# A change to a kernel

A Trainium2 kernel in Tile for eight cores. Each change is traced through the code before it is run; then its result is given, and at the end why.

## The inputs

From the reference program:

~~~python
kernel_name = 'mk_seq_postln_d1_jaxref_r8_c23313'
_drawn_inputs = setup_float32
def setup_float32(seed: int=0):
    np.random.seed(seed)
    _w = jnp.asarray
    def _L0_attn_setup():
        import math
        import jax, jax.numpy as jnp
        import numpy as np
        B, C, D = (4, 256, 128)
        DQ = DV = 64
        H = 16
        key = jax.random.key(0)
        kx, kq, kk, kv, kw = jax.random.split(key, 5)
        x = jax.random.normal(kx, (B, C, D), dtype=jnp.float32)
        Q = jax.random.normal(kq, (DQ, D, H), dtype=jnp.float32) / math.sqrt(D)
        K = jax.random.normal(kk, (DQ, D, H), dtype=jnp.float32) / math.sqrt(D)
        V = jax.random.normal(kv, (DV, D, H), dtype=jnp.float32) / math.sqrt(D)
        W = jax.random.normal(kw, (D, DV, H), dtype=jnp.float32) / math.sqrt(DV)
        return {'x': x, 'Q': Q, 'K': K, 'V': V, 'W': W}
    _L0_attn_in = _L0_attn_setup()
    def _L0_ffn_setup():
        import jax, jax.numpy as jnp
        import numpy as np
        B, T, C, H, E, K = (4, 128, 128, 512, 8, 2)
        key = jax.random.key(0)
        ks = jax.random.split(key, 5)
        scale = 0.02
        return {'x': jax.random.normal(ks[0], (B, T, C), dtype=jnp.float32), 'Wg': jax.random.normal(ks[1], (C, E), dtype=jnp.float32) * scale, 'W1': jax.random.normal(ks[2], (E, C, H), dtype=jnp.float32) * scale, 'W3': jax.random.normal(ks[3], (E, C, H), dtype=jnp.float32) * scale, 'W2': jax.random.normal(ks[4], (E, H, C), dtype=jnp.float32) * scale}
    _L0_ffn_in = _L0_ffn_setup()
    _d = {'L0_attn_x': _L0_attn_in['x'], 'L0_attn_Q': _L0_attn_in['Q'], 'L0_attn_K': _L0_attn_in['K'], 'L0_attn_V': _L0_attn_in['V'], 'L0_attn_W': _L0_attn_in['W'], 'L0_ffn_Wg': _L0_ffn_in['Wg'], 'L0_ffn_W1': _L0_ffn_in['W1'], 'L0_ffn_W3': _L0_ffn_in['W3'], 'L0_ffn_W2': _L0_ffn_in['W2']}
    _x0 = _d['L0_attn_x']
    _d['L0_attn_x'] = jax.random.normal(jax.random.fold_in(jax.random.key(0), 1), (32, 256, 128), dtype=_x0.dtype)
    del _x0
    return _d
def setup_float32(seed=0):
    import zlib
    import numpy as np
    out = dict(_drawn_inputs(seed))
    spreads = {}
    factors = {'L0_attn_Q': 8.0,
     'L0_attn_K': 8.0,
     'L0_ffn_Wg': 7.786,
     'L0_ffn_W1': 6.866,
     'L0_ffn_W3': 6.826,
     'L0_ffn_W2': 6.834}
    for name, (base, spread) in spreads.items():
        noise = np.random.default_rng([zlib.crc32(name.encode()), seed]).standard_normal(out[name].shape)
        drawn = base * np.exp(spread * noise) if base else spread * noise
        out[name] = jnp.asarray(drawn.astype(out[name].dtype))
    for name, factor in factors.items():
        out[name] = (out[name] * factor).astype(out[name].dtype)
    return out
def setup_inputs():
    return {k: jnp.asarray(v).astype(jnp.bfloat16) for k, v in setup_float32(0).items()}
~~~

## The kernel

This version passes the check below.

~~~python
from contextlib import ExitStack
import concourse.bass as bass
import concourse.tile as tile
from concourse import mybir
from concourse.kernels.custom_comms.operand import get_peer_info
from concourse.libnrt import PhysicalAddress, logical_to_physical_core_id
BF = mybir.dt.bfloat16
F16 = mybir.dt.float16
F32 = mybir.dt.float32
ACT = mybir.ActivationFunctionType
ALU = mybir.AluOpType
AX = mybir.AxisListType
H = 16
C = 104
def input_shard_spec():
    return {"L0_attn_x": (("core_a", "core_b", "hbm"), None, None)}
def kernel(tc, ins, outs):
    nc = tc.nc
    x_d, Q_d, K_d, V_d, W_d = (ins["L0_attn_" + k] for k in ("x", "Q", "K", "V", "W"))
    Wg_d, W1_d, W3_d, W2_d = (ins["L0_ffn_" + k] for k in ("Wg", "W1", "W3", "W2"))
    out_d = outs[0]
    with (
        tc.sbuf_pool(name="c", bufs=1) as cp,
        tc.sbuf_pool(name="w", bufs=3) as wp,
        tc.tile_pool(name="d", bufs=1, space=bass.MemoryType.DRAM) as dp,
        tc.psum_pool(name="ps", bufs=8) as ps,
        ExitStack() as stack,
    ):
        xtm = cp.tile([128, 8, 128], BF, name="xtm")
        xv = x_d[:, :, :].flatten_outer_dims().rearrange("(n p) d -> p n d", p=128)
        nc.sync.dma_start(out=xtm[:, 0:4], in_=xv[:, 0:4])
        qk = cp.tile([128, 2048], BF, name="qk")
        nc.sync.dma_start(out=qk[0:64, :], in_=Q_d[:, :, :].rearrange("q d h -> q (d h)"))
        nc.scalar.dma_start(out=qk[64:128, :], in_=K_d[:, :, :].rearrange("q d h -> q (d h)"))
        vn = cp.tile([64, 2048], BF, name="vn")
        nc.scalar.dma_start(out=vn[:], in_=V_d[:, :, :].rearrange("q d h -> q (d h)"))
        nc.sync.dma_start(out=xtm[:, 4:8], in_=xv[:, 4:8])
        wn = cp.tile([128, 1024], BF, name="wn")
        nc.sync.dma_start(out=wn[:], in_=W_d[:, :, :].rearrange("d v h -> d (v h)"))
        wg = cp.tile([128, 8], BF, name="wg")
        nc.sync.dma_start(out=wg[:], in_=Wg_d[:, :])
        w1 = cp.tile([128, 8, 512], BF, name="w1")
        w3 = cp.tile([128, 8, 512], BF, name="w3")
        w2 = cp.tile([128, 8, 4, 128], BF, name="w2")
        nc.sync.dma_start(out=w1[:], in_=W1_d[:, :, :].rearrange("e c h -> c e h"))
        nc.sync.dma_start(out=w3[:], in_=W3_d[:, :, :].rearrange("e c h -> c e h"))
        nc.sync.dma_start(out=w2[:], in_=W2_d[:, :, :].rearrange("e (j p) c -> p e j c", p=128))
        idf = cp.tile([128, 128], F32, name="idf")
        nc.gpsimd.memset(idf[:], 0.0)
        ident = nc.gpsimd.affine_select(out=idf[:], in_=idf[:], pattern=[[-1, 128]], compare_op=ALU.not_equal,
                                        fill=1.0, base=0, channel_multiplier=1)
        idb = cp.tile([128, 128], BF, name="idb")
        idh = cp.tile([128, 128], F16, name="idh")
        nc.vector.tensor_copy(idb[:], idf[:])
        nc.vector.tensor_copy(idh[:], idf[:])
        id16 = cp.tile([128, 128], BF, name="id16")
        nc.vector.tensor_scalar(id16[:], idf[:], 16.0, None, op0=ALU.mult)
        nhalf = cp.tile([128, 4], F32, name="nhalf")
        nc.vector.memset(nhalf[:], -0.5)
        every = [cp.tile([128, n, 7, 256], BF, name="every%d" % i) for i, n in enumerate((2, 1, 1))]
        for t in (every[0][:, 0], every[0][:, 1], every[1][:, 0], every[2][:, 0]):
            m = nc.gpsimd.memset(t.bitcast(F32), 0.0)
            tc.add_manual_dep(m.ins, ident.ins.name,
                              mybir.DependencyInfo(mybir.DependencyClass.NoSync, mybir.DependencyReason.DATA),
                              reason="the identity comes first")
        xT = cp.tile([128, 1024], BF, name="xT")
        qkw = cp.tile([128, 2, H, 64], BF, name="qkw")
        vw = cp.tile([128, H, 64], BF, name="vw")
        ww = cp.tile([128, 8, 128], BF, name="ww")
        wnp = cp.tile([128, H, 64], BF, name="wnp")
        def W_warm(n):
            pt = ps.tile([128, 128], F32, tag="s", name="pt")
            for _ in range(n):
                nc.tensor.matmul(pt[:], lhsT=idb[:], rhs=idb[:], start=True, stop=True)
        def W_x(hf):
            pt = ps.tile([128, 4, 128], BF, tag="s", name="pt")
            for t in range(4):
                nc.tensor.transpose(pt[:, t, :], xtm[:, 4 * hf + t, :], idb[:])
            nc.vector.tensor_copy(xT[:, 512 * hf:512 * hf + 512], pt[:].rearrange("p a b -> p (a b)"))
        def W_qk(h, n):
            qkv = qk[:].rearrange("p (d h) -> p h d", h=H)
            pt = ps.tile([128, n, 2, 64], BF, tag="s", name="pt")
            for i in range(n):
                nc.tensor.transpose(pt[:, i].rearrange("p a b -> p (a b)"), qkv[:, h + i, :], idb[:])
            nc.vector.tensor_copy(qkw[:, 0, h:h + n, :], pt[:, :, 0, :])
            nc.scalar.copy(qkw[:, 1, h:h + n, :], pt[:, :, 1, :])
        def W_v():
            vnv = vn[:].rearrange("p (d h) -> p h d", h=H)
            pt = ps.tile([128, 16, 64], BF, tag="s", name="pt")
            for i in range(16):
                nc.tensor.transpose(pt[:, i, :], vnv[:, i, :], idb[0:64, 0:64])
            nc.vector.tensor_copy(vw[:, 0:8, :], pt[:, 0:8, :])
            nc.any.tensor_copy(vw[:, 8:16, :], pt[:, 8:16, :])
        def W_wp(i):
            nc.gpsimd.tensor_copy(wnp[:, 4 * i:4 * i + 4, :], wn[:].rearrange("p (v h) -> p h v", h=H)[:, 4 * i:4 * i + 4, :])
        sel = cp.tile([128, 2, 2, 128], F16, name="sel")
        def W_sel(t):
            nc.gpsimd.memset(sel[:, t], 0.0)
            for n in range(2):
                nc.gpsimd.affine_select(out=sel[:, t, n], in_=sel[:, t, n], pattern=[[2, 128]],
                                        compare_op=ALU.not_equal, fill=1.0, base=n - 128 * t, channel_multiplier=-1)
        def W_w():
            pt = ps.tile([128, 8, 128], BF, tag="s", name="pt")
            for i in range(8):
                nc.tensor.transpose(pt[:, i, :], wnp[:, 2 * i:2 * i + 2, :].rearrange("p a b -> p (a b)"), idb[:])
            nc.any.tensor_copy(ww[:], pt[:])
        outv = out_d[:, :, :].rearrange("(r b) (p n) d -> p b r (n d)", p=128, b=4)
        outsb = cp.tile([128, 8, 128], BF, name="outsb")
        rl = cp.tile([128, 8, H], F32, name="rl")
        rk_all = cp.tile([128, 4, 2, 8], F16, name="rk_all")
        rs_all = cp.tile([128, 8], F32, name="rs_all")
        bad = cp.tile([128, 1], mybir.dt.int32, name="bad")
        flag = cp.tile([128, 32], BF, name="flag")
        def iota(shape, pattern, base, mult, dt, name):
            t = cp.tile([128] + shape, dt, name=name)
            nc.gpsimd.iota(t[:], pattern, base=base, channel_multiplier=mult, allow_small_or_imprecise_dtypes=True)
            return t
        i8 = iota([8], [[1, 8]], 0, 0, F32, "i8")
        ic = iota([C, 8], [[1, C], [0, 8]], 1, 0, F16, "ic")
        cmask = cp.tile([128, 128], F32, name="cmask")
        nc.gpsimd.memset(cmask[:], 0.0)
        nc.gpsimd.affine_select(out=cmask[:], in_=cmask[:], pattern=[[-1, 128]], compare_op=ALU.is_ge, fill=-3e38,
                                base=0, channel_multiplier=1)
        tri = cp.tile([128, 128], BF, name="tri")
        nc.gpsimd.memset(tri[:], 1.0)
        nc.gpsimd.affine_select(out=tri[:], in_=tri[:], pattern=[[1, 128]], compare_op=ALU.is_gt, fill=0.0, base=0,
                                channel_multiplier=-1)
        ones = cp.tile([128, 128], BF, name="ones")
        nc.vector.memset(ones[:], 1.0)
        again = dp.tile([128, 4, 7, 256], BF, name="again")
        flags = cp.tile([128, 8, 32], BF, name="flags")
        nc.gpsimd.memset(flags[:], 0.0)
        cc = stack.enter_context(tc.collective(replica_groups=[list(range(8))], shared_outs=[t[:] for t in every] + [flags[:], again[:]],
                                               sems=6))
        def gather(bs, sems, every):
            for arm in tc.SwitchCoreId([mybir.EngineType.Pool], n=256):
                rank = arm.logical % 8
                base = arm.logical - rank
                pas = [PhysicalAddress.from_phys(logical_to_physical_core_id(base + r, arm.node_id_4), node_id=arm.node_id_4)
                       for r in range(8)]
                assert pas[rank].phys == arm.pa.phys
                if rank == 0:
                    tot = sum(bin(get_peer_info(pas[r], pas[0]).peer_dma_mask).count("1") for r in range(1, 8))
                    cc.wait_entry_barrier(synchronizes=[every[:]])
                    cc.wait_inc(cc.sems[sems], tot * len(bs), acquire=[every[:]])
                else:
                    pi = get_peer_info(arm.pa, pas[0])
                    if every is again:
                        for b in bs:
                            nc.gpsimd.dma_start(
                                out=again[:, b], in_=outsb[:, 2 * b:2 * b + 2, :].rearrange("p a b -> p (a b)")
                                .unsqueeze(1).to_broadcast([128, 7, 256]))
                    for b in bs:
                        cc.remote_dma(every[:, b - bs[0], rank - 1, :], outsb[:, 2 * b:2 * b + 2, :].rearrange("p a b -> p (a b)"),
                                      remote_sem=cc.sems[sems], pid=pi.peer_pid,
                                      routing_id=pi.peer_routing_id, dma_engine_mask=pi.peer_dma_mask)
            for b in bs:
                nc.scalar.dma_start(out=outv[:, b, 0], in_=outsb[:, 2 * b:2 * b + 2, :].rearrange("p a b -> p (a b)"))
                nc.sync.dma_start(out=outv[:, b, 1:8], in_=every[:, b - bs[0]])
        groups = [[]]
        def phase(inst):
            groups[-1].append(inst)
            if len(groups) > 1:
                for p in groups[-2]:
                    tc.add_manual_dep(inst.ins, p.ins.name,
                                      mybir.DependencyInfo(mybir.DependencyClass.NoSync, mybir.DependencyReason.DATA),
                                      reason="keep the activation table")
        tiny = cp.tile([128, 1], F32, name="tiny")
        nc.vector.memset(tiny[:], 0.0)
        def new_phase(func):
            groups.append([])
            phase(nc.scalar.activation(tiny[:], tiny[:], func))
        epst = cp.tile([128, 1], F32, name="epst")
        nc.vector.memset(epst[:], 1e-5)
        def layernorm_last(r, dst):
            st = wp.tile([128, 2, 6], F32, tag="st", name="st")
            mv = wp.tile([128, 2, 2], F32, tag="mv", name="mv")
            rs = wp.tile([128, 2], F32, tag="rs", name="rs")
            for i in range(2):
                nc.vector.bn_stats(st[:, i, :], r[:, i, :])
                nc.vector.bn_aggr(mv[:, i, :], st[:, i, :])
            nc.scalar.activation(rs[:], mv[:, :, 1], ACT.Abs_reciprocal_sqrt, bias=epst[:])
            for i in range(2):
                nc.vector.tensor_scalar(dst[:, i, :], r[:, i, :], mv[:, i, 0:1], rs[:, i:i + 1],
                                        op0=ALU.subtract, op1=ALU.mult)
        def layernorm(r, dst, n, eps, rs=None):
            st = wp.tile([128, n, 6], F32, tag="st", name="st")
            mv = wp.tile([128, n, 2], F32, tag="mv", name="mv")
            for i in range(n):
                nc.vector.bn_stats(st[:, i, :], r[:, i, :])
            for i in range(n):
                nc.vector.bn_aggr(mv[:, i, :], st[:, i, :])
            if rs is None:
                rs = wp.tile([128, n], F32, tag="rs", name="rs")
            nc.vector.tensor_scalar(rs[:, 0:n], mv[:, :, 1], eps, None, op0=ALU.add)
            nc.gpsimd.tensor_tensor(rs[:, 0:n], rs[:, 0:n], nhalf[:, 0:n], op=ALU.pow)
            for i in range(n):
                nc.vector.tensor_scalar(dst[:, i, :], r[:, i, :], mv[:, i, 0:1], rs[:, i:i + 1],
                                        op0=ALU.subtract, op1=ALU.mult)
        qkTs, vs = {}, {}
        def start_half(hf):
            qkTs[hf] = wp.tile([128, 2, 8, 512], F16, tag="qkT", name="qkT", bufs=2)
            vs[hf] = wp.tile([128, 4, H, 65], F16, tag="v", name="v", bufs=2)
            nc.gpsimd.memset(vs[hf][:, :, :, 64:65], 1.0)
        def P_qk(hf, p, w):
            pj = ps.tile([128, 512], F32, tag="s", name="pj")
            nc.tensor.matmul(pj[:], lhsT=qkw[:, w, 2 * p:2 * p + 2, :].rearrange("p a b -> p (a b)"),
                             rhs=xT[:, 512 * hf:512 * hf + 512], start=True, stop=True)
            nc.any.tensor_copy(qkTs[hf][:, w, p, :], pj[:])
        def P_v(hf, t, g):
            pj = ps.tile([128, 8, 64], F32, tag="s", name="pj")
            nc.tensor.matmul(pj[:].rearrange("p a b -> p (a b)"),
                             lhsT=xT[:, 512 * hf + 128 * t:512 * hf + 128 * t + 128],
                             rhs=vw[:, 8 * g:8 * g + 8, :].rearrange("p a b -> p (a b)"),
                             start=True, stop=True)
            nc.any.tensor_copy(vs[hf][:, t, 8 * g:8 * g + 8, 0:64], pj[:])
        D = {}
        def S(b, p):
            d = D.setdefault(b, {})
            if p == 0:
                d["y"] = wp.tile([128, 2, H, 64], F16, tag="y", name="y", bufs=2)
            qkT = qkTs[b // 2]
            o = 256 * (b % 2)
            s = [ps.tile([128, 512], F32, tag="s", name="s") for _ in range(2)]
            for j in range(2):
                q = qkT[64 * j:64 * j + 64, 0, p, :]
                k = qkT[64 * j:64 * j + 64, 1, p, :]
                nc.tensor.matmul(s[j][:, 0:256], lhsT=k[:, o:o + 128], rhs=q[:, o:o + 256], start=True, stop=True)
                nc.tensor.matmul(s[j][:, 256:384], lhsT=k[:, o + 128:o + 256], rhs=q[:, o + 128:o + 256],
                                 start=True, stop=True)
            e = wp.tile([128, 2, 3, 128], BF, tag="e", name="e", bufs=6)
            for j in range(2):
                phase(nc.scalar.activation(e[:, j].rearrange("p b c -> p (b c)"), s[j][:, 0:384], ACT.Exp,
                                           scale=0.5 / 64))
            nc.gpsimd.affine_select(out=e[:, :, 0:3:2, :], in_=e[:, :, 0:3:2, :],
                                    pattern=[[0, 2], [0, 2], [1, 128]], compare_op=ALU.is_ge,
                                    fill=0.0, base=0, channel_multiplier=-1)
            d["e", p] = e
        def V(b, p):
            d = D[b]
            e, v, vt = d["e", p], vs[b // 2], 2 * (b % 2)
            yp = ps.tile([128, 2, 2, 65], F32, tag="s", name="yp")
            for j in range(2):
                hh = 2 * p + j
                nc.tensor.matmul(yp[:, 0, j, :], lhsT=e[:, j, 0, :], rhs=v[:, vt, hh, :], start=True, stop=True)
                nc.tensor.matmul(yp[:, 1, j, :], lhsT=e[:, j, 1, :], rhs=v[:, vt, hh, :], start=True, stop=False)
                nc.tensor.matmul(yp[:, 1, j, :], lhsT=e[:, j, 2, :], rhs=v[:, vt + 1, hh, :],
                                 start=False, stop=True)
            rr = rl[:, 2 * b:2 * b + 2, 2 * p:2 * p + 2]
            nc.vector.reciprocal(rr, yp[:, :, :, 64])
            nc.vector.tensor_tensor(d["y"][:, :, 2 * p:2 * p + 2, :], yp[:, :, :, 0:64],
                                    rr.unsqueeze(3).to_broadcast([128, 2, 2, 64]), op=ALU.mult)
        def T(b, qt):
            pt = ps.tile([128, 8, 128], F16, tag="s", name="pty")
            for p in range(8):
                nc.tensor.transpose(pt[:, p, :],
                                    D[b]["y"][:, qt, 2 * p:2 * p + 2, :].rearrange("p a b -> p (a b)"), idh[:])
            D[b]["yT", qt] = wp.tile([128, 8, 128], F16, tag="yT", name="yT", bufs=2)
            if b == 3:
                nc.scalar.copy(D[b]["yT", qt][:], pt[:])
            else:
                nc.vector.tensor_copy(D[b]["yT", qt][:], pt[:])
        def Z(b, qt):
            if qt == 0:
                D[b]["r1"] = ps.tile([128, 2, 128], F32, tag="s", name="r1")
            r1 = D[b]["r1"]
            nc.tensor.matmul(r1[:, qt, :], lhsT=id16[:], rhs=xtm[:, 2 * b + qt, :], start=True, stop=False)
            for p in range(8):
                nc.tensor.matmul(r1[:, qt, :], lhsT=D[b]["yT", qt][:, p, :], rhs=ww[:, p, :], start=False,
                                 stop=(p == 7))
            if qt == 1:
                D[b]["x1"] = wp.tile([128, 2, 128], F16, tag="x1", name="x1", bufs=4)
                with tc.high_priority():
                    layernorm(r1, D[b]["x1"], 2, 256e-5, rs_all[:, 2 * b:2 * b + 2])
        def R1(b):
            with tc.high_priority():
                R1_(b)
        def R1_(b):
            d = D[b]
            d["x1T"] = wp.tile([128, 2, 128], F16, tag="x1T", name="x1T", bufs=2)
            pt = ps.tile([128, 2, 128], F16, tag="s", name="ptx")
            for t in range(2):
                nc.tensor.transpose(pt[:, t, :], d["x1"][:, t, :], idh[:])
            nc.vector.tensor_copy(d["x1T"][:], pt[:])
        def R2(b):
            with tc.high_priority():
                R2_(b)
        def R2_(b):
            d = D[b]
            lg = ps.tile([128, 2, 8], F32, tag="s", name="lg")
            for t in range(2):
                nc.tensor.matmul(lg[:, t, :], lhsT=d["x1T"][:, t, :], rhs=wg[:], start=True, stop=True)
            m8 = wp.tile([128, 2, 8], F32, tag="m8", name="m8")
            ix = wp.tile([128, 2, 8], mybir.dt.uint32, tag="ix", name="ix")
            for t in range(2):
                nc.vector.max_with_indices(m8[:, t, :], ix[:, t, :], lg[:, t, :])
            oh = wp.tile([128, 2, 2, 8], F32, tag="oh", name="oh")
            nc.vector.tensor_tensor(oh[:], i8[:].unsqueeze(1).unsqueeze(1).to_broadcast([128, 2, 2, 8]),
                                    ix[:, :, 0:2].unsqueeze(3).to_broadcast([128, 2, 2, 8]), op=ALU.is_equal)
            mk = wp.tile([128, 2, 8], BF, tag="mk", name="mk")
            nc.vector.tensor_tensor(mk[:], oh[:, :, 0, :], oh[:, :, 1, :], op=ALU.add)
            d["mk"], d["m8"], d["oh"] = mk, m8, oh
        def R3(b):
            with tc.high_priority():
                R3_(b)
        def R3_(b):
            d = D[b]
            mk = d["mk"]
            cu = ps.tile([128, 2, 8], F32, tag="s", name="cu")
            nc.tensor.matmul(cu[:, 0, :], lhsT=tri[:], rhs=mk[:, 0, :], start=True, stop=True)
            nc.tensor.matmul(cu[:, 1, :], lhsT=tri[:], rhs=mk[:, 1, :], start=True, stop=False)
            nc.tensor.matmul(cu[:, 1, :], lhsT=ones[:], rhs=mk[:, 0, :], start=False, stop=True)
            rk = rk_all[:, b]
            nc.vector.scalar_tensor_tensor(rk, cu[:], 1.0, mk[:], op0=ALU.add, op1=ALU.mult)
            pm = wp.tile([128, 2, C, 8], F16, tag="pm", name="pm", bufs=2)
            for t in range(2):
                nc.vector.tensor_tensor(pm[:, t], ic[:], rk[:, t:t + 1, :].to_broadcast([128, C, 8]),
                                        op=ALU.is_equal)
            d["pm"] = pm
        def R4(b):
            with tc.high_priority():
                R4_(b)
        def R4_(b):
            d = D[b]
            m8, oh, pm = d["m8"], d["oh"], d["pm"]
            df = wp.tile([128, 2, 1], F32, tag="df", name="df")
            nc.vector.tensor_tensor(df[:], m8[:, :, 0:1], m8[:, :, 1:2], op=ALU.subtract)
            nc.scalar.activation(df[:], df[:], ACT.Tanh, scale=0.5)
            gg = wp.tile([128, 2, 2], F32, tag="gg", name="gg")
            nc.vector.tensor_scalar(gg[:, :, 0:1], df[:], 0.5, 0.5, op0=ALU.mult, op1=ALU.add)
            nc.vector.tensor_scalar(gg[:, :, 1:2], df[:], -0.5, 0.5, op0=ALU.mult, op1=ALU.add)
            og = wp.tile([128, 2, 2, 8], F32, tag="og", name="og")
            nc.vector.tensor_tensor(og[:].rearrange("p a b c -> p (a b) c"),
                                    oh[:].rearrange("p a b c -> p (a b) c"),
                                    gg[:].rearrange("p a b -> p (a b)").unsqueeze(2).to_broadcast([128, 4, 8]),
                                    op=ALU.mult)
            cb = wp.tile([128, 2, 8], F16, tag="cb", name="cb", bufs=2)
            nc.vector.tensor_tensor(cb[:], og[:, :, 0, :], og[:, :, 1, :], op=ALU.add)
            d["cb"] = cb
        def R5(b, k):
            d = D[b]
            t, e = k // 4, 2 * (k % 4)
            if k == 0:
                d["pg"] = wp.tile([128, 2, 8, C], F16, tag="pg", name="pg", bufs=2)
            nc.gpsimd.tensor_tensor(d["pg"][:, t, e:e + 2], d["pm"][:, t, :, e:e + 2].rearrange("p c e -> p e c"),
                                    d["cb"][:, t, e:e + 2].unsqueeze(2).to_broadcast([128, 2, C]), op=ALU.mult)
        def X(b):
            d = D[b]
            d["xgT"] = wp.tile([128, 8, C], F16, tag="xgT", name="xgT", bufs=3)
            d["eos"] = wp.tile([C, 8, 128], BF, tag="eos", name="eos", bufs=3)
            for g in range(2):
                xp = ps.tile([128, 4 * C], F32, tag="s", name="xp")
                for t in range(2):
                    nc.tensor.matmul(xp[:], lhsT=d["x1"][:, t, :],
                                     rhs=d["pm"][:, t, C // 2 * g:C // 2 * g + C // 2, :].rearrange("p a b -> p (a b)"),
                                     start=(t == 0), stop=(t == 1))
                nc.any.tensor_copy(d["xgT"][:, :, C // 2 * g:C // 2 * g + C // 2],
                                   xp[:].rearrange("p (c e) -> p e c", e=8))
        def Hs(b, e):
            d = D[b]
            hp = [ps.tile([128, 4 * C], F32, tag="s", name="hp") for _ in range(2)]
            for i, w in enumerate((w1, w3)):
                for j in range(4):
                    nc.tensor.matmul(hp[i][:, C * j:C * j + C], lhsT=w[:, e, 128 * j:128 * j + 128],
                                     rhs=d["xgT"][:, e, :], start=True, stop=True)
            sl = wp.tile([128, 4 * C], BF, tag="sl", name="sl")
            phase(nc.scalar.activation(sl[:], hp[0][:], ACT.Silu))
            hid = wp.tile([128, 4 * C], BF, tag="hid", name="hid", bufs=4)
            nc.vector.tensor_tensor(hid[:], sl[:], hp[1][:], op=ALU.mult)
            d["hid", e] = hid
        def E(b, e):
            d = D[b]
            if e % 4 == 0 or (b == 3 and e == 7):
                d["eo"] = ps.tile([C, 4, 128], F32, tag="s", name="eo")
            for j in range(4):
                nc.tensor.matmul(d["eo"][:, e % 4, :], lhsT=d["hid", e][:, C * j:C * j + C], rhs=w2[:, e, j, :],
                                 start=(j == 0), stop=(j == 3))
            if b == 3 and e == 6:
                with tc.high_priority():
                    nc.vector.tensor_copy(d["eos"][:, 4:7, :], d["eo"][:, 0:3, :])
            elif b == 3 and e == 7:
                with tc.high_priority():
                    nc.vector.tensor_copy(d["eos"][:, 7, :], d["eo"][:, 3, :])
            elif e % 4 == 3:
                nc.any.tensor_copy(d["eos"][:, e - 3:e + 1, :], d["eo"][:])
        def M(b, t):
            d = D[b]
            if t == 0:
                d["mg"] = wp.tile([C, 2, 8, 128], F16, tag="mg", name="mg", bufs=2)
            pt = ps.tile([C, 8, 128], F16, tag="s", name="ptg")
            for e in range(8):
                nc.tensor.transpose(pt[:, e, :], d["pg"][:, t, e, :], idh[:])
            nc.any.tensor_copy(d["mg"][:, :, :, 64 * t:64 * t + 64], pt[:].rearrange("c e (q n) -> c n e q", n=2))
        def Cm(b, part):
            d = D[b]
            if part == 0:
                d["cm"] = ps.tile([128, 2, 128], F32, tag="s", name="cm")
            cm = d["cm"]
            for t in range(2):
                for k in range(2 if part == 0 else 0):
                    nc.tensor.matmul(cm[:, t, :], lhsT=sel[:, k, t, :], rhs=d["x1"][:, k, :],
                                     start=(t == 0 and k == 0), stop=False, skip_group_check=True)
                for e in ((0, 1, 2, 3), (4, 5, 6, 7), (4, 5, 6), (7,))[part]:
                    nc.tensor.matmul(cm[:, t, :], lhsT=d["mg"][:, t, e, :], rhs=d["eos"][:, e, :],
                                     start=False, stop=(t == 1 and e == 7), skip_group_check=True)
            if part == 1:
                with tc.high_priority():
                    layernorm(cm, outsb[:, 2 * b:2 * b + 2, :], 2, 1e-5)
            if part == 3:
                layernorm_last(cm, outsb[:, 2 * b:2 * b + 2, :])
        def pipeline(first, items, second, extra, lag=2):
            n = len(items)
            for i in range(n + lag):
                if i < n:
                    first(*items[i])
                for f in extra.get(i, []):
                    f()
                if i >= lag:
                    second(*items[i - lag])
        def L(f, *a):
            return lambda: f(*a)
        def join(*ds):
            out = {}
            for d in ds:
                for k, v in d.items():
                    out.setdefault(k, []).extend(v)
            return out
        def spread(fs, n):
            return {i: fs[len(fs) * i // n:len(fs) * (i + 1) // n] for i in range(n)}
        def pairs(bs):
            return [(b, p) for b in bs for p in range(8)]
        def check():
            n = 8 * H
            fl = cp.tile([128, n + 8 + 64], BF, name="fl")
            lo = cp.tile([128, n], F32, name="lo")
            rlv = rl[:].rearrange("p a b -> p (a b)")
            nc.vector.tensor_scalar(lo[:], rlv, 1e-30, None, op0=ALU.is_ge)
            nc.vector.scalar_tensor_tensor(fl[:, 0:n], rlv, 1e30, lo[:], op0=ALU.is_le, op1=ALU.mult)
            nc.vector.tensor_scalar(fl[:, n:n + 8], rs_all[:], 1e-15, None, op0=ALU.is_ge)
            nc.vector.tensor_scalar(fl[:, n + 8:], rk_all[:].rearrange("p a b c -> p (a b c)"), float(C), None,
                                    op0=ALU.is_le)
            tot = cp.tile([128, 1], BF, name="tot")
            with nc.allow_low_precision("counts to 200, exact in bf16"):
                nc.vector.tensor_reduce(tot[:], fl[:], axis=AX.X, op=ALU.add)
            pa = ps.tile([128, 512], F32, tag="s", name="pa")
            pb = ps.tile([128, 512], F32, tag="s", name="pb")
            for t in (pa, pb):
                nc.tensor.matmul(t[:, 511:512], lhsT=ones[:], rhs=tot[:], start=True, stop=True)
            D["psum"] = pa, pb
            nc.vector.tensor_scalar(flag[:], pa[:, 511:512].to_broadcast([128, 32]), 128 * (n + 72) - 0.5, None,
                                    op0=ALU.is_lt)
        def share():
            cc.remote_dma_broadcast_einops(flags[:], flag[:], remote_sem=cc.sems[4], repeat="R p f -> S p R f")
            cc.wait_inc(cc.sems[4], 16, acquire=[flags[:]])
            nc.vector.tensor_reduce(bad[:], flags[:, :, 0], axis=AX.X, op=ALU.max)
        def safe(b, pa, pb):
            def tile_(shape, dt, name):
                return wp.tile(shape, dt, tag="safe_" + name, name="safe_" + name, bufs=1)
            tok = slice(256 * b, 256 * b + 256)
            vy = wp.tile([128, 2, 2, 1024], F32, tag="qkT", name="vy", bufs=2)
            v = vy[:, 0]
            y = vy[:, 1].rearrange("p a (h d) -> p a h d", h=H)
            for t in range(2):
                for g in range(2):
                    pj = pa[:, 0:512]
                    nc.tensor.matmul(pj, lhsT=xT[:, 256 * b + 128 * t:256 * b + 128 * t + 128],
                                     rhs=vw[:, 8 * g:8 * g + 8, :].rearrange("p a b -> p (a b)"),
                                     start=True, stop=True)
                    nc.vector.tensor_copy(v[:, t, 512 * g:512 * g + 512], pj)
            for h in range(H):
                qk_ = tile_([64, 2, 256], F32, "qk")
                for w in range(2):
                    pj = pa[0:64, 0:256]
                    nc.tensor.matmul(pj, lhsT=qkw[:, w, h, :], rhs=xT[:, tok], start=True, stop=True)
                    nc.vector.tensor_copy(qk_[:, w, :], pj)
                for t in range(2):
                    n = 128 * (t + 1)
                    sp = pb[:, 0:256]
                    nc.tensor.matmul(sp[:, 0:n], lhsT=qk_[:, 0, 128 * t:128 * t + 128], rhs=qk_[:, 1, 0:n],
                                     start=True, stop=True)
                    sc = tile_([128, 256], F32, "sc")
                    if t:
                        nc.vector.tensor_scalar(sc[:, 0:128], sp[:, 0:128], 0.5 / 64, None, op0=ALU.mult)
                    nc.vector.scalar_tensor_tensor(sc[:, n - 128:n], sp[:, n - 128:n], 0.5 / 64, cmask[:],
                                                   op0=ALU.mult, op1=ALU.add)
                    mx = tile_([128, 1], F32, "mx")
                    nc.vector.tensor_reduce(mx[:], sc[:, 0:n], axis=AX.X, op=ALU.max)
                    nc.vector.tensor_scalar(sc[:, 0:n], sc[:, 0:n], mx[:], None, op0=ALU.subtract)
                    pe = tile_([128, 256], F32, "pe")
                    nc.scalar.activation(pe[:, 0:n], sc[:, 0:n], ACT.Exp)
                    l = tile_([128, 1], F32, "l")
                    nc.vector.tensor_reduce(l[:], pe[:, 0:n], axis=AX.X, op=ALU.add)
                    nc.vector.reciprocal(l[:], l[:])
                    pT = tile_([128, 2, 128], F32, "pT")
                    yp = pb[:, 256:320]
                    for k in range(t + 1):
                        pt = pa[:, 256:384]
                        nc.tensor.transpose(pt, pe[:, 128 * k:128 * k + 128], idf[:])
                        nc.vector.tensor_copy(pT[:, k, :], pt)
                    for k in range(t + 1):
                        nc.tensor.matmul(yp, lhsT=pT[:, k, :], rhs=v[:, k, 64 * h:64 * h + 64],
                                         start=(k == 0), stop=(k == t))
                    nc.vector.tensor_scalar(y[:, t, h, :], yp, l[:], None, op0=ALU.mult)
            ww32 = tile_([128, 8, 128], F32, "ww")
            nc.vector.tensor_copy(ww32[:], ww[:])
            wg32 = tile_([128, 8], F32, "wg")
            nc.vector.tensor_copy(wg32[:], wg[:])
            x1 = tile_([128, 2, 128], F32, "x1")
            x1T = tile_([128, 2, 128], F32, "x1T")
            x1Tb = tile_([128, 256], BF, "x1Tb")
            r = tile_([128, 2, 128], F32, "r")
            cbs = tile_([128, 2, 8], F32, "cb")
            for t in range(2):
                yT = tile_([128, 8, 128], F32, "yT")
                for p in range(8):
                    pt = pa[:, 256:384]
                    nc.tensor.transpose(pt, y[:, t, 2 * p:2 * p + 2, :].rearrange("p a b -> p (a b)"), idf[:])
                    nc.vector.tensor_copy(yT[:, p, :], pt)
                z = pa[:, 384:512]
                for p in range(8):
                    nc.tensor.matmul(z, lhsT=yT[:, p, :], rhs=ww32[:, p, :], start=(p == 0), stop=(p == 7))
                nc.vector.scalar_tensor_tensor(r[:, t, :], z, 1.0 / 16, xtm[:, 2 * b + t, :],
                                               op0=ALU.mult, op1=ALU.add)
            layernorm(r, x1, 2, 1e-5)
            for t in range(2):
                pt = pa[:, 256:384]
                nc.tensor.transpose(pt, x1[:, t, :], idf[:])
                nc.vector.tensor_copy(x1T[:, t, :], pt)
                nc.vector.tensor_copy(x1Tb[:, 128 * t:128 * t + 128], pt)
                lg = pb[:, 320:328]
                nc.tensor.matmul(lg, lhsT=x1T[:, t, :], rhs=wg32[:], start=True, stop=True)
                m8 = tile_([128, 8], F32, "m8")
                ix = tile_([128, 8], mybir.dt.uint32, "ix")
                nc.vector.max_with_indices(m8[:], ix[:], lg)
                oh = tile_([128, 2, 8], F32, "oh")
                nc.vector.tensor_tensor(oh[:], i8[:].unsqueeze(1).to_broadcast([128, 2, 8]),
                                        ix[:, 0:2].unsqueeze(2).to_broadcast([128, 2, 8]), op=ALU.is_equal)
                df = tile_([128, 1], F32, "df")
                nc.vector.tensor_tensor(df[:], m8[:, 0:1], m8[:, 1:2], op=ALU.subtract)
                nc.scalar.activation(df[:], df[:], ACT.Tanh, scale=0.5)
                gg = tile_([128, 2], F32, "gg")
                nc.vector.tensor_scalar(gg[:, 0:1], df[:], 0.5, 0.5, op0=ALU.mult, op1=ALU.add)
                nc.vector.tensor_scalar(gg[:, 1:2], df[:], -0.5, 0.5, op0=ALU.mult, op1=ALU.add)
                nc.vector.tensor_scalar(oh[:, 0, :], oh[:, 0, :], gg[:, 0:1], None, op0=ALU.mult)
                nc.vector.scalar_tensor_tensor(cbs[:, t, :], oh[:, 1, :], gg[:, 1:2], oh[:, 0, :],
                                               op0=ALU.mult, op1=ALU.add)
            r2 = tile_([128, 2, 128], F32, "r2")
            nc.vector.tensor_copy(r2[:], x1[:])
            for e in range(8):
                hid = tile_([128, 4, 256], BF, "hid")
                for j in range(4):
                    hp = [pa[:, 0:256], pa[:, 256:512]]
                    for i, w in enumerate((w1, w3)):
                        nc.tensor.matmul(hp[i], lhsT=w[:, e, 128 * j:128 * j + 128], rhs=x1Tb[:],
                                         start=True, stop=True)
                    sl = tile_([128, 256], BF, "sl")
                    nc.scalar.activation(sl[:], hp[0], ACT.Silu)
                    nc.vector.tensor_tensor(hid[:, j, :], sl[:], hp[1], op=ALU.mult)
                for t in range(2):
                    eo = pb[:, 384:512]
                    for j in range(4):
                        nc.tensor.matmul(eo, lhsT=hid[:, j, 128 * t:128 * t + 128], rhs=w2[:, e, j, :],
                                         start=(j == 0), stop=(j == 3))
                    nc.vector.scalar_tensor_tensor(r2[:, t, :], eo, cbs[:, t, e:e + 1], r2[:, t, :],
                                                   op0=ALU.mult, op1=ALU.add)
            sel32 = tile_([128, 2, 2, 128], F32, "sel")
            nc.vector.tensor_copy(sel32[:], sel[:])
            for n in range(2):
                z = pa[:, 256 + 128 * n:384 + 128 * n]
                for t in range(2):
                    nc.tensor.matmul(z, lhsT=sel32[:, t, n, :], rhs=r2[:, t, :], start=(t == 0), stop=(t == 1))
                nc.vector.tensor_copy(r[:, n, :], z)
            layernorm(r, outsb[:, 2 * b:2 * b + 2, :], 2, 1e-5)
        def guard():
            rv = nc.values_load(bad[0:1, 0:1], min_val=0, max_val=1)
            with tc.If(rv > 0, preferred_fallthrough_block=False):
                for b in range(4):
                    safe(b, *D["psum"])
                gather([0, 1, 2, 3], 5, again)
        def gates(b, step, n):
            return {step + i: [L(R5, b, n * i + k) for k in range(n)] for i in range(8 // n)}
        with tc.manual_schedule(engines={mybir.EngineType.PE, mybir.EngineType.Pool}):
            new_phase(ACT.Exp)
            start_half(0)
            start_half(1)
            W_warm(20)
            W_x(0)
            W_qk(0, 4)
            P_qk(0, 0, 0)
            P_qk(0, 0, 1)
            W_qk(4, 8)
            P_qk(0, 1, 0)
            P_qk(0, 1, 1)
            qk2 = {p: [L(P_qk, 0, p, 0), L(P_qk, 0, p, 1)] for p in range(8)}
            p1 = [L(P_qk, 1, p, w) for p in range(8) for w in range(2)]
            v1 = [L(P_v, 1, t, g) for g in range(2) for t in range(4)]
            p1 = p1[0:4] + v1[0:2] + p1[4:8] + v1[2:4] + p1[8:12] + v1[4:6] + p1[12:16] + v1[6:8]
            pipeline(S, pairs(range(4)), V, join({
                0: qk2[2], 1: [L(W_v)] + qk2[3], 2: [L(P_v, 0, 0, 0), L(P_v, 0, 1, 0), L(W_qk, 12, 4)] + qk2[4],
                3: qk2[5] + [L(P_v, 0, 0, 1)], 4: qk2[6] + [L(P_v, 0, 1, 1)], 5: qk2[7] + [L(W_x, 1)],
                6: [L(P_v, 0, 2, 0), L(P_v, 0, 3, 0)], 10: [L(W_w)], 9: [L(W_sel, 0)], 11: [L(W_sel, 1)], 7: [L(P_v, 0, 2, 1), L(P_v, 0, 3, 1)],
                12: [L(T, 0, 0), L(T, 0, 1)], 13: [L(Z, 0, 0)], 14: [L(Z, 0, 1)], 18: [L(R1, 0)], 19: [L(R2, 0)],
                21: [L(R3, 0), L(R4, 0)], 23: [L(X, 0)], 34: [L(M, 0, 0)]},
                {k: [L(R5, 0, i)] for i, k in enumerate((22, 24, 26, 28, 30, 32, 33, 34))}, {
                20: [L(T, 1, 0), L(T, 1, 1)], 21: [L(Z, 1, 0)], 22: [L(Z, 1, 1)], 26: [L(R1, 1)], 27: [L(R2, 1)],
                29: [L(R3, 1), L(R4, 1)], 31: [L(X, 1)]}, {
                28: [L(T, 2, 0)], 29: [L(T, 2, 1)], 30: [L(Z, 2, 0)], 31: [L(Z, 2, 1)]},
                {4 + i: [L(W_wp, i)] for i in range(4)}, {8 + i: p1[3 * i // 2:3 * (i + 1) // 2] for i in range(16)}), lag=3)
            new_phase(ACT.Silu)
            pipeline(Hs, pairs(range(4)), E, join(gates(1, 0, 2), {
                1: [L(R1, 2)], 2: [L(T, 3, 0), L(R2, 2), L(M, 0, 1)], 3: [L(T, 3, 1), L(Z, 3, 0)],
                5: [L(Z, 3, 1)], 6: [L(R3, 2), L(R4, 2)], 11: [L(X, 2)],
                8: [L(Cm, 0, 0)], 9: [L(R1, 3)], 10: [L(R2, 3)],
                13: [L(R3, 3), L(R4, 3)], 12: [L(Cm, 0, 1)], 16: [L(X, 3)]}, gates(2, 7, 2), gates(3, 15, 2), {
                6: [L(M, 1, 0)], 7: [L(M, 1, 1)], 13: [L(M, 2, 0)], 14: [L(M, 2, 1)],
                16: [L(Cm, 1, 0)], 19: [L(Cm, 1, 1)],
                20: [L(M, 3, 0), lambda: gather([0, 1], 0, every[0])],
                21: [L(M, 3, 1)], 22: [L(check)], 24: [L(Cm, 2, 0)], 27: [L(Cm, 2, 1)],
                28: [L(share), lambda: gather([2], 1, every[1])], 33: [L(Cm, 3, 0)]}), lag=3)
            Cm(3, 2)
            new_phase(ACT.Abs_reciprocal_sqrt)
            Cm(3, 3)
        gather([3], 2, every[2])
        guard()
~~~

## The check

Each version is built for the chip and then run in the instruction-level simulator with its race detector on. The run must end, and the outputs must be finite and agree with the reference within bounds. A version can fail by a data race, a semaphore race, a deadlock, NaN or inf, wrong values, a read of memory that it has not written, or a refusal by the build. The simulator fills memory that was never written with NaN and refuses most reads of bytes that still belong to an earlier tile. Tile gives a tile its slot at its first write; tiles of one tag take their slots in the order in which the code first writes them, while other ready work may be reordered; a deadlock over slots is found when the kernel is built.

## Change 1, to the kernel above

~~~diff
--- before.py
+++ after.py
@@ -228,7 +228,7 @@
                 nc.tensor.matmul(s[j][:, 0:256], lhsT=k[:, o:o + 128], rhs=q[:, o:o + 256], start=True, stop=True)
                 nc.tensor.matmul(s[j][:, 256:384], lhsT=k[:, o + 128:o + 256], rhs=q[:, o + 128:o + 256],
                                  start=True, stop=True)
-            e = wp.tile([128, 2, 3, 128], BF, tag="e", name="e", bufs=6)
+            e = wp.tile([128, 2, 3, 128], BF, tag="e", name="e", bufs=7)
             for j in range(2):
                 phase(nc.scalar.activation(e[:, j].rearrange("p b c -> p (b c)"), s[j][:, 0:384], ACT.Exp,
                                            scale=0.5 / 64))
@@ -408,14 +408,15 @@
                     layernorm(cm, outsb[:, 2 * b:2 * b + 2, :], 2, 1e-5)
             if part == 3:
                 layernorm_last(cm, outsb[:, 2 * b:2 * b + 2, :])
-        def pipeline(first, items, second, extra, lag=2):
+        def pipeline(first, items, second, extra, lag, g=1):
             n = len(items)
-            for i in range(n + lag):
-                if i < n:
+            for k in range(0, n + lag, g):
+                for i in range(k, min(k + g, n)):
                     first(*items[i])
-                for f in extra.get(i, []):
-                    f()
-                if i >= lag:
+                for i in range(k, min(k + g, n + lag)):
+                    for f in extra.get(i, []):
+                        f()
+                for i in range(max(k, lag), min(k + g, n + lag)):
                     second(*items[i - lag])
         def L(f, *a):
             return lambda: f(*a)
@@ -605,7 +606,7 @@
                 20: [L(T, 1, 0), L(T, 1, 1)], 21: [L(Z, 1, 0)], 22: [L(Z, 1, 1)], 26: [L(R1, 1)], 27: [L(R2, 1)],
                 29: [L(R3, 1), L(R4, 1)], 31: [L(X, 1)]}, {
                 28: [L(T, 2, 0)], 29: [L(T, 2, 1)], 30: [L(Z, 2, 0)], 31: [L(Z, 2, 1)]},
-                {4 + i: [L(W_wp, i)] for i in range(4)}, {8 + i: p1[3 * i // 2:3 * (i + 1) // 2] for i in range(16)}), lag=3)
+                {4 + i: [L(W_wp, i)] for i in range(4)}, {7 + i: p1[3 * i // 2:3 * (i + 1) // 2] for i in range(16)}), lag=4, g=2)
             new_phase(ACT.Silu)
             pipeline(Hs, pairs(range(4)), E, join(gates(1, 0, 2), {
                 1: [L(R1, 2)], 2: [L(T, 3, 0), L(R2, 2), L(M, 0, 1)], 3: [L(T, 3, 1), L(Z, 3, 0)],
~~~

### Trace

1. Diff in order.
 - Tag "e" in `wp`: `bufs=6` becomes 7, one more [128, 2, 3, 128] BF slot.
 - `pipeline`: loses the default `lag=2`, gains `g=1`; runs g calls of `first`, then extras of g steps, then g calls of `second`.
 - First pipeline call: `p1` moves from keys 8..23 to 7..22; `lag=4, g=2`. Touches the PE and Pool order, the PSUM tag "s" and tags e, y, qkT, v, yT.

2. Space first, since a whole-kernel total near the limit needs bytes. The e slot is 2·3·128·2 = 1536 B, so e goes from 9216 to 10752.
 - `cp`, padded to 32 B: xtm, qk, vn, wn 12288; wg 32; w1, w3, w2 24576; identities 1280; nhalf 32; every 14336; xT 2048; qkw 4096; vw, ww, wnp 6144; sel 1024; outsb 2048; rl 512; rk_all, rs_all, bad, flag, i8 288; ic 1664; cmask, tri, ones 1024; flags 512; tiny, epst 64; fl, lo, tot 960. Sum 72928.
 - `wp`: st, mv, rs 384; qkT 32768 (vy is also 16384 a slot); v 16640; y 8192; e 10752; yT 4096; x1 2048; x1T 1024; m8, ix, oh, mk 864; pm 6656; df, gg, og 576; cb 64; pg 6656; xgT 4992; eos 6144; sl 2496; hid 3328; mg 8192. Sum 115872.
 - The safe_ tags, one slot each: 22880, of which ww, yT 8192; qk, hid, sel 6144; sc, pe, pT, x1, x1T, r, r2 7168; x1Tb, sl 1024; small ones 352.
 - Total 211680 B. The Trainium skill's SBUF page gives about 208 KiB usable after the DMA scratch. About 1,200 B are left; an eighth e slot would not have fitted. Any unprinted reservation above what is left would break this, but no line shows one.

3. Does every caller still bind? The first passes `lag=4, g=2`; the Silu call passes `lag=3` and takes g=1. With g=1 each k runs `first(k)` if k<n, extras of k, `second(k-3)` if k≥3: the old order exactly.

4. First call by hand, n=32, k=0,2,…,34. k=0: S0, S1, keys 0 and 1, no V, since max(0,4)=4 exceeds 2. k=4: S4, S5, keys 4 and 5, V0, V1. k=20: S20, S21, keys 20, 21, V16, V17. k=34: no S, keys 34, 35, V30, V31. Every V 0..31 runs once, and key 34 (`M(0, 0)`, the last R5) still runs.

5. Could S read a qkT slice before its write? Half 0: p=0,1 are projected before the pipeline. Keys 0,1 write p=2,3 before S2, S3. Keys 2,3 write p=4,5 before S4, S5; their qkw heads 8..11 come from `W_qk(4, 8)`. Keys 4,5 write p=6,7 before S6, S7; heads 12..15 come from `W_qk(12, 4)` at key 2. Every pair is one group ahead.

6. Half 1 is the one whose keys the change shifts. Reordered `p1` has 24 entries: 0-3 are p0,1; 4,5 v; 6-9 p2,3; 10,11 v; 12-15 p4,5; 16,17 v; 18-21 p6,7; 22,23 v. Key 7+i runs 3i//2 up to 3(i+1)//2.
 - Entry 0 is at key 7, after `W_x(1)` at key 5. Entry 3 is at key 9, before S16.
 - Entry 9 is at key 13, before S18. Entries 13-15 are at keys 16, 17, in group k=16, before S20 at k=20.
 - Entry 21: i=14 gives range 21:22, key 21, in group k=20. S22 and S23 open k=22, so p=7 is written in time. The old key 22 would have come after S23; the shift closes that.

7. V's values. V0..V3 at k=4,6 need t=0,1, g=0: key 2, after `W_v` at key 1. V4 at k=8 needs g=1: keys 3, 4. V8 (b=1, t=2,3) at k=12 needs key 6; V12 needs key 7. V16 at k=20 needs entries 4,5 at key 10; V20 needs 16,17 at key 18; V24 needs 10,11 at key 14; V28 at k=32 needs 22,23 at key 22. All precede.

8. Does T read y before the longer lag delivers it? b=0 ends with V7 at k=10; T is key 12. b=1: V15 at k=18; T at 20. b=2: V23 at k=26; T at 28. b=3: V31 at k=34; T follows in the Silu pipeline. T runs before V in its own group, yet its V is one group earlier each time.

9. Slots of e. Writes before V0: S0..S5, six tiles. S6, S7 come after V0, V1 and make S2..S7, again six live. The eighth tile S7 reuses S0's slot, whose reader V0 is earlier on PE. No cycle with seven.
 y has two slots: y(2) is first written by V16 at k=20, after T(0) at 12; y(3) by V24 at k=28, after T(1) at k=20. yT: T(1) follows Z(0,1) and T(2) follows Z(1,1).

10. PSUM, eight slots of tag "s". Two S calls in a row open four tiles, each released by an Exp whose e slot is free by step 9. The only tile held over a group is `r1`: for b=0 from key 13 (k=12) to key 14 (k=14), across V8, V9, S14, S15. In code order at most r1 and the two tiles of the current call are unavoidable. Z(1) and Z(2) likewise; keys 30, 31 share a group.

11. Pool order: each affine_select follows its own Exp; W_wp at keys 4..7 precedes W_w at 10; R5 from key 22 follows R3, R4 at 21. `M(0, 0)` reads pg t=0, written by R5 k=0..3 at keys 22..28. Each dependency points backwards in code, so the PE and Pool queues cannot form a ring. Exp still precedes the Silu group through `phase`.

12. The tail (gather semaphores, check, guard) is unchanged. The riskiest read is S23's of qkT p=7, closed by entry 21 landing at key 21; next is SBUF with about 1,200 B to spare. No fault was found, so the forecast is a run that ends with the same arithmetic.

Verdict before the run: it passes the check (chance of passing: 90 in 100).

### Result

The version passed the check.

## Why change 1 passed

A near version read memory that it had not written, or went out of bounds:

~~~text
concourse.bass_interp.WorkerFailure: Worker process crashed during simulation: 1 (exit code 1), 2 (exit code 1), 3 (exit code 1), 4 (exit code 1), 5 (exit code 1), 6 (exit code 1), 7 (exit code 1), 8 (exit code 1)
Worker 1 raised RuntimeError: Attempt to read data for sbuf tensor qkT_185 (id: 44) accessed memory that's uninitialized
(The other workers' errors are in this exception's `raised`, and on stderr.)
~~~

From that version to this one:

~~~diff
--- before.py
+++ after.py
@@ -607,5 +607,5 @@
                 29: [L(R3, 1), L(R4, 1)], 31: [L(X, 1)]}, {
                 28: [L(T, 2, 0)], 29: [L(T, 2, 1)], 30: [L(Z, 2, 0)], 31: [L(Z, 2, 1)]},
-                {4 + i: [L(W_wp, i)] for i in range(4)}, {8 + i: p1[3 * i // 2:3 * (i + 1) // 2] for i in range(16)}), lag=4, g=2)
+                {4 + i: [L(W_wp, i)] for i in range(4)}, {7 + i: p1[3 * i // 2:3 * (i + 1) // 2] for i in range(16)}), lag=4, g=2)
             new_phase(ACT.Silu)
             pipeline(Hs, pairs(range(4)), E, join(gates(1, 0, 2), {
~~~

It holds because each batch-2 projection lands at least one group before the score matmuls that read it. With `g=2`, `pipeline` runs both `first` calls of a group before any extra of that group, so a `P_qk` keyed to step 22 would be issued after `S` calls 22 and 23.

The tightest of these batch-2 reads is that of call 23 (b=2, p=7). Its `k` operand is `qkTs[1]`, w=1, p=7, written by `P_qk(1, 7, 1)`, entry 21 of the reordered `p1`. For i=14 the slice is `p1[21:22]`. `{7 + i: ...}` puts it at key 21, in the group starting at 20, whose extras run before `S` calls 22 and 23.

In the near version `8 + i` put that entry at key 22, after call 23. Every other half-1 projection was still early enough: entry 20 at key 21, entry 15 at key 18. The message names `qkT` and uninitialized memory; it names no instruction, but the w=1, p=7 block is the only one that the near version's order reads before its write.

The rule comes from the code and the message: a read that program order places ahead of the only write has no producer to wait for. The kernel before the change used key 22 safely because its extras at 22 preceded `S` call 23.

On a chip. No chip run of this version is shown, and a pass in the simulator leaves that open.

The trace in hindsight. Step 6 decided it, placing entry 21 at key 21 and noting that key 22 would come after call 23; the near version's run agrees. Step 2's total of 211680 bytes recounts correctly, and the pass settles its doubt about a further reservation above the bytes left: the build found space. The pass also agrees, for the build and simulator, with the slot conclusions of steps 9 and 10.

To carry over. When a software pipeline is regrouped so that several first-stage calls run before the group's extras, recompute for every extra that produces a first-stage operand whether its key falls in an earlier group than the consumer.
